# Adding a third list of register-addressed row fetches, issued from the ACT queue, for layer 0 of the ordered GNN path

A Trainium2 kernel in Tile, reviewed for correctness before it was run.

## The reference

~~~python
import numpy as np
import jax
import jax.numpy as jnp
def _softmax(x, axis=-1):
    return jax.nn.softmax(x, axis=axis)
def _gelu(x):
    return jax.nn.gelu(x, approximate=True)
def _silu(x):
    return jax.nn.silu(x)
def _sigmoid(x):
    return jax.nn.sigmoid(x)
def _layernorm(x, axis=-1, eps=1e-05):
    m = jnp.mean(x, axis=axis, keepdims=True)
    v = jnp.var(x, axis=axis, keepdims=True)
    return (x - m) / jnp.sqrt(v + eps)
def _scatter_add(tgt, idx, src, axis=0):
    return tgt.at[idx].add(src)
def _segment_sum(src, seg, n):
    return jax.ops.segment_sum(src, seg, n)
kernel_name = 'mk_gnn_resnorm_d1_gnn_r8_859a8e'
def setup_inputs(seed: int=0):
    np.random.seed(seed)
    _w = jnp.asarray
    def _rec_inputs():
        import jax
        import jax.numpy as jnp
        _gk = jax.random.key(seed)
        x = -0.0003713 + 1 * jax.random.normal(jax.random.fold_in(_gk, 1), (12500, 128), jnp.float32)
        src = jax.random.randint(jax.random.fold_in(_gk, 2), (200000,), 0, 12500, jnp.int32)
        dst = jax.random.randint(jax.random.fold_in(_gk, 3), (200000,), 0, 12500, jnp.int32)
        _o = jnp.argsort(dst, stable=True)
        src = src[_o]
        dst = dst[_o]
        edge_type_8 = jax.random.randint(jax.random.fold_in(_gk, 12), (200000,), 0, 8, jnp.int32)
        return (x, src, dst, edge_type_8)
    x, src, dst, edge_type_8 = _rec_inputs()
    def _L0_gnn_setup():
        import jax, jax.numpy as jnp
        import numpy as np
        N_NODES = 12500
        N_EDGES = 200000
        HIDDEN = 128
        N_REL = 8
        N_BASES = 8
        N_LAYERS = 2
        def _rgcn_conv(x, src, dst, et, basis, comp, root, bias):
            W = jnp.einsum('rb,bio->rio', comp, basis)
            xw = jnp.einsum('ni,rio->nro', x, W)
            msgs = xw[src, et]
            seg = dst * N_REL + et
            summed = jax.ops.segment_sum(msgs, seg, num_segments=N_NODES * N_REL)
            cnt = jax.ops.segment_sum(jnp.ones((msgs.shape[0],), x.dtype), seg, num_segments=N_NODES * N_REL)
            mean = summed / jnp.maximum(cnt, 1.0)[:, None]
            agg = mean.reshape(N_NODES, N_REL, HIDDEN).sum(axis=1)
            return agg + x @ root + bias
        key = jax.random.key(seed)
        ks = jax.random.split(key, 8)
        x = jax.random.normal(ks[0], (N_NODES, HIDDEN), dtype=jnp.float32)
        edge_index = jax.random.randint(ks[1], (2, N_EDGES), 0, N_NODES, dtype=jnp.int64)
        edge_type = jax.random.randint(ks[2], (N_EDGES,), 0, N_REL, dtype=jnp.int64)
        s = 1.0 / np.sqrt(HIDDEN)
        basis = jax.random.normal(ks[3], (N_LAYERS, N_BASES, HIDDEN, HIDDEN), dtype=jnp.float32) * s
        comp = jax.random.normal(ks[4], (N_LAYERS, N_REL, N_BASES), dtype=jnp.float32) * (1.0 / np.sqrt(N_BASES))
        root = jax.random.normal(ks[5], (N_LAYERS, HIDDEN, HIDDEN), dtype=jnp.float32) * s
        bias = jnp.zeros((N_LAYERS, HIDDEN), dtype=jnp.float32)
        return {'x': x, 'edge_index': edge_index, 'edge_type': edge_type, 'basis': basis, 'comp': comp, 'root': root, 'bias': bias}
    _L0_gnn_all = _L0_gnn_setup()
    _L0_gnn_in = {k: v for k, v in _L0_gnn_all.items() if k in ('basis', 'comp', 'root', 'bias')}
    del _L0_gnn_all
    return {'x': x, 'src': src, 'dst': dst, 'edge_type_8': edge_type_8, 'L0_gnn_basis': _L0_gnn_in['basis'], 'L0_gnn_comp': _L0_gnn_in['comp'], 'L0_gnn_root': _L0_gnn_in['root'], 'L0_gnn_bias': _L0_gnn_in['bias']}
def reference(x, src, dst, edge_type_8, L0_gnn_basis, L0_gnn_comp, L0_gnn_root, L0_gnn_bias):
    import jax
    import jax.numpy as jnp
    def _L0_gnn_ref(x, edge_index, edge_type, basis, comp, root, bias):
        import jax, jax.numpy as jnp
        import numpy as np
        N_NODES = 12500
        N_EDGES = 200000
        HIDDEN = 128
        N_REL = 8
        N_BASES = 8
        N_LAYERS = 2
        def _rgcn_conv(x, src, dst, et, basis, comp, root, bias):
            W = jnp.einsum('rb,bio->rio', comp, basis)
            xw = jnp.einsum('ni,rio->nro', x, W)
            msgs = xw[src, et]
            seg = dst * N_REL + et
            summed = jax.ops.segment_sum(msgs, seg, num_segments=N_NODES * N_REL)
            cnt = jax.ops.segment_sum(jnp.ones((msgs.shape[0],), x.dtype), seg, num_segments=N_NODES * N_REL)
            mean = summed / jnp.maximum(cnt, 1.0)[:, None]
            agg = mean.reshape(N_NODES, N_REL, HIDDEN).sum(axis=1)
            return agg + x @ root + bias
        src, dst = (edge_index[0], edge_index[1])
        h = x
        for l in range(N_LAYERS):
            h_new = _rgcn_conv(h, src, dst, edge_type, basis[l], comp[l], root[l], bias[l])
            h_new = jax.nn.relu(h_new)
            h = h_new + h
        return h
    edge_index = jnp.stack([src, dst])
    x = _layernorm(x + _L0_gnn_ref(x, edge_index, edge_type_8, L0_gnn_basis, L0_gnn_comp, L0_gnn_root, L0_gnn_bias), axis=-1)
    return x
_drawn_inputs = setup_inputs
def setup_inputs(seed=0):
    import zlib
    import numpy as np
    out = dict(_drawn_inputs(seed))
    spreads = {'L0_gnn_bias': (0.0, 0.1)}
    factors = {}
    for name, (base, spread) in spreads.items():
        noise = np.random.default_rng([zlib.crc32(name.encode()), seed]).standard_normal(out[name].shape)
        drawn = base * np.exp(spread * noise) if base else spread * noise
        out[name] = jnp.asarray(drawn.astype(out[name].dtype))
    for name, factor in factors.items():
        out[name] = (out[name] * factor).astype(out[name].dtype)
    return out
~~~

## The kernel before

This version passed the check below.

Parts that the change does not touch are left out, as marked.

~~~python
from contextlib import ExitStack
import concourse.bass as bass
import concourse.tile as tile
from concourse import mybir
from concourse.masks import make_identity
from concourse._compat import with_exitstack
F32 = mybir.dt.float32
F16 = mybir.dt.float16
I32 = mybir.dt.int32
U8 = mybir.dt.uint8
BF16 = mybir.dt.bfloat16
AF = mybir.ActivationFunctionType
ALU = mybir.AluOpType
AX = mybir.AxisListType
PSUM = bass.MemoryType.PSUM
DRAM = bass.MemoryType.DRAM
P_MAX = 128
@with_exitstack
def general_path(
    ctx: ExitStack,
    tc: tile.TileContext,
    x: bass.AP,
# ... lines 23 to 30 left out
):
    nc = tc.nc
    P = 128
    N, D = x.shape
    E = src.shape[0]
    L, NB = basis.shape[0], basis.shape[1]
    R = comp.shape[1]
    NT = (N + P - 1) // P
    G = 4
    NACC = 2
    T = -(-E // (P * G)) * G
    NG = T // G
    FULL = E // T
    TAIL = E - FULL * T
    ROWS = NT * P * R
    SPARE = N * R + R
    assert SPARE + P <= ROWS and D == P and FULL == P - 1 and R * NT <= 1024
    const = ctx.enter_context(tc.tile_pool(name="g_const", bufs=1))
    dram = ctx.enter_context(tc.tile_pool(name="g_dram", bufs=1, space=DRAM))
    src_i = const.tile([P, T], I32, name="src_i")
    key_f = const.tile([P, T], F32, name="key_f")
    lo_h = const.tile([P, T], F16, name="lo_h")
    hk_f = const.tile([P, T], F32, name="hk_f")
    pad0 = 96
    with tc.tile_pool(name="g_edges", bufs=1) as ep:
        dst_i = ep.tile([P, T], I32, name="dst_i")
        et_i = ep.tile([P, T], I32, name="et_i")
# ... lines 58 to 62 left out
        ia = ep.tile([P, T], I32, name="ia")
        fa = ep.tile([P, T], F32, name="fa")
        etf = ep.tile([P, T], F32, name="etf")
# ... lines 66 to 70 left out
        ib = ep.tile([P, T], I32, name="ib")
        fb = ep.tile([P, T], F32, name="fb")
# ... lines 73 to 75 left out
    ident = const.tile([P, P], F32, name="ident")
    make_identity(nc, ident)
    jmp = const.tile([P, P], I32, name="jmp")
    nc.gpsimd.iota(jmp, pattern=[[1, P]], base=0, channel_multiplier=-1)
    earlier = const.tile([P, P], F32, name="earlier")
    nc.vector.tensor_scalar(earlier, jmp, 0.0, None, op0=ALU.is_lt)
    lo_io = const.tile([P, P], F16, name="lo_io")
    nc.gpsimd.iota(lo_io, pattern=[[1, P]], base=0, channel_multiplier=0,
                   allow_small_or_imprecise_dtypes=True)
    hk_io = const.tile([P, NT * R], F16, name="hk_io")
    nc.gpsimd.iota(hk_io, pattern=[[1, NT * R]], base=0, channel_multiplier=0,
                   allow_small_or_imprecise_dtypes=True)
    spare = const.tile([P, 1], F32, name="spare")
    nc.gpsimd.iota(spare, pattern=[[0, 1]], base=SPARE, channel_multiplier=1,
                   allow_small_or_imprecise_dtypes=True)
    eps = const.tile([P, 1], F32, name="eps")
    nc.vector.memset(eps, 1e-5)
    FREE = ROWS * D // P
    ZC = FREE // 14
    accs = [[dram.tile([ROWS, D], F32, name=f"acc{l}_{i}") for i in range(NACC)] for l in range(L)]
    h1_d = dram.tile([N, D], F32, name="h1_d")
# ... lines 97 to 101 left out
    w_sb = const.tile([P, L, R + 1, D], F32, name="w_sb")
    bias_sb = const.tile([P, L, D], F32, name="bias_sb")
    x_sb = const.tile([P, NT, D], F32, name="x_sb")
    h1_sb = const.tile([P, NT, D], F32, name="h1_sb")
    inv = const.tile([P, NT * R], F32, name="inv")
    idx = const.tile([P, T], I32, name="idx")
    def weights():
        with tc.tile_pool(name="g_wload", bufs=1) as wp:
            comp_sb = wp.tile([P, L * R * NB], F32, name="comp_sb")
# ... lines 111 to 114 left out
            for l in range(L):
                b_sb = wp.tile([P, NB, D], F32, name="b_sb")
# ... lines 117 to 126 left out
        NF = N // P
# ... lines 128 to 132 left out
    def edges(l, table, cnt):
        AHEAD = 3
        with ExitStack() as es:
            gp = es.enter_context(tc.tile_pool(name=f"g_gp{l}", bufs=AHEAD + 2))
            wk = es.enter_context(tc.tile_pool(name=f"g_wk{l}", bufs=2))
            pk_p = es.enter_context(tc.tile_pool(name=f"g_pk{l}", bufs=3, space=PSUM))
            pa_p = es.enter_context(tc.tile_pool(name=f"g_pa{l}", bufs=3, space=PSUM))
            rows = {}
            def gather(g):
                rows[g] = gp.tile([P, G, D], F32, name="rows")
# ... lines 143 to 149 left out
            for g in range(NG):
                ts = slice(g * G, (g + 1) * G)
                pk = pk_p.tile([P, G, P], F32, name="pk")
# ... lines 153 to 155 left out
                same = wk.tile([P, G, P], F32, name="same", bufs=3)
                nc.vector.tensor_tensor(same, pk, key_f[:, ts].unsqueeze(2).to_broadcast([P, G, P]),
                                        op=ALU.is_equal)
                if l == 0:
                    dup = wk.tile([P, G, P], F32, name="dup")
                    nc.vector.tensor_tensor(dup, same, earlier[:, None, :].to_broadcast([P, G, P]),
                                            op=ALU.mult)
                    n_dup = wk.tile([P, G], F32, name="n_dup")
                    nc.vector.tensor_reduce(n_dup, dup, axis=AX.X, op=ALU.max)
                    off = wk.tile([P, G], F32, name="off")
# ... lines 166 to 168 left out
                    lo1 = wk.tile([P, G, P], F16, name="lo1")
# ... lines 170 to 172 left out
                    hk1 = wk.tile([P, G, NT * R], F16, name="hk1")
# ... lines 174 to 183 left out
                pa = pa_p.tile([P, G, D], F32, name="pa")
                for j in range(G):
                    nc.tensor.matmul(pa[:, j, :], same[:, j, :], xg[:, j, :], start=True, stop=True)
                sums = gp.tile([P, G, D], F32, name="sums")
# ... lines 188 to 196 left out
    def nodes(l, h_sb):
        last = l == L - 1
        with ExitStack() as es:
            sp = es.enter_context(tc.tile_pool(name=f"g_sp{l}", bufs=2))
            wk = es.enter_context(tc.tile_pool(name=f"g_nw{l}", bufs=2))
            pt_p = es.enter_context(tc.tile_pool(name=f"g_pt{l}", bufs=2, space=PSUM))
            po_p = es.enter_context(tc.tile_pool(name=f"g_po{l}", bufs=2, space=PSUM))
            for nt in range(NT):
# ... lines 205 to 207 left out
                for i in range(NACC):
                    si = sp.tile([P, R * D], F32, name=f"s{i}")
# ... lines 210 to 212 left out
                diag = wk.tile([P, R, P], F32, name="diag")
# ... lines 214 to 216 left out
                mT = wk.tile([P, R + 1, P], F32, name="mT")
                for r0 in range(0, R + 1, 4):
                    r1 = min(r0 + 4, R + 1)
                    pt = pt_p.tile([P, 4, P], F32, name=f"pt{r0}", bufs=2)
# ... lines 221 to 228 left out
                po = po_p.tile([P, D], F32, name="po")
                for r in range(R + 1):
                    nc.tensor.matmul(po[:n], mT[:, r, :n], w_sb[:, l, r, :], start=(r == 0), stop=(r == R))
                y = wk.tile([P, D], F32, name="y")
                nc.vector.tensor_add(y[:n], po[:n], bias_sb[:n, l, :])
                h_new = wk.tile([P, D], F32, name="h_new") if last else h1_sb[:, nt, :]
# ... lines 235 to 239 left out
                v = wk.tile([P, D], F32, name="v")
                nc.vector.tensor_add(v[:n], h_new[:n], x_sb[:n, nt, :])
                st = wk.tile([P, nc.vector.BN_STATS_DIM], F32, name="st")
                nc.vector.bn_stats(st[:n], v[:n])
                mv = wk.tile([P, nc.vector.BN_AGGR_DIM], F32, name="mv")
                nc.vector.bn_aggr(mv[:n], st[:n])
                rs = wk.tile([P, 1], F32, name="rs")
                nc.scalar.activation(rs[:n], mv[:n, 1:2], AF.Sqrt, bias=eps[:n])
                nc.vector.reciprocal(rs[:n], rs[:n])
                o = wk.tile([P, D], F32, name="o")
                nc.vector.tensor_scalar(o[:n], v[:n], mv[:n, 0:1], rs[:n], op0=ALU.subtract, op1=ALU.mult)
                nc.scalar.dma_start(out[n0:n0 + n, :], o[:n])
    with tc.tile_pool(name="g_cntp", bufs=1, space=PSUM) as cp:
        cnt = cp.tile([P, 2, 512], F32, name="cnt")
        with tc.tile_pool(name="g_zp", bufs=1) as zp:
            zeros = zp.tile([P, ZC], F32, name="zeros")
            nc.vector.memset(zeros, 0.0)
            for l in range(L):
                zero(l, zeros)
        weights()
        edges(0, x, cnt)
        half = NT * R // 2
        for c in range(2):
            nc.vector.tensor_scalar(inv[:, c * half:(c + 1) * half], cnt[:, c, :half], 1.0, None, op0=ALU.max)
        nc.vector.reciprocal(inv, inv)
    nodes(0, x_sb)
    edges(1, h1_d, None)
    nodes(1, h1_sb)
class Plan:
    def __init__(self, tc, lanes):
        nc = tc.nc
        self.engines = {"PE": nc.tensor, "ACT": nc.scalar, "DVE": nc.vector, "POOL": nc.gpsimd, "SP": nc.sync}
        self.sems = {e: tc.alloc_semaphore(f"s_{e}") for e in self.engines}
        self.lanes = {}
        for kind, n in lanes.items():
            for i in range(n):
                self.sems[kind, i] = tc.alloc_semaphore(f"s_{kind}{i}")
            self.lanes[kind] = [n, 0]
        self.ops = []
        self.count = {p: 0 for p in self.sems}
        self.writer, self.readers = {}, {}
        self.known = {e: {} for e in self.engines}
        self.signals = {e: set() for e in self.engines}
        self.lazy = False
    def mark(self, eng):
        self.signals[eng].add(self.count[eng])
    def add(self, eng, emit, reads=(), writes=(), lane=None, n=1, after=()):
        raw, war = {}, {}
        writes = list(writes) + [c for c in reads if c[0] in self.banks]
        def need(d, op):
            proc, at = self.ops[op][0:2]
            d[proc] = max(d.get(proc, 0), at)
        me = len(self.ops)
        for c in (*reads, *after):
            if c in self.writer:
                need(raw, self.writer[c])
        for c in writes:
            if c in self.writer:
                need(raw, self.writer[c])
            for op in self.readers.get(c, ()):
                need(war, op)
        for c in reads:
            self.readers.setdefault(c, []).append(me)
        for c in writes:
            self.writer[c] = me
            self.readers[c] = []
        if lane is not None:
            k, i = self.lanes[lane]
            proc = (lane, i)
            self.lanes[lane][1] = (i + 1) % k
            if self.count[proc]:
                need(war, self.last[proc])
            step = 16 * n
        else:
            proc, step = eng, 1
            if eng == "PE":
                raw.pop(eng, None)
                war.pop(eng, None)
        known = self.known[eng]
        waits = {}
        for d, exact in ((raw, True), (war, False)):
            for p, at in d.items():
                if known.get(p, 0) >= at or waits.get(p, 0) >= at:
                    continue
                if p in self.signals and (self.lazy or not exact):
                    later = [a for a in self.signals[p] if a >= at]
                    at = min(later) if later else at
                waits[p] = max(at, waits.get(p, 0))
        for p in list(waits):
            for o in waits:
                if o != p and self.seen[o, waits[o]].get(p, 0) >= waits[p]:
                    del waits[p]
                    break
        for p, at in waits.items():
            if p in self.signals:
                self.signals[p].add(at)
            for o, a in self.seen[p, at].items():
                known[o] = max(known.get(o, 0), a)
            known[p] = max(known.get(p, 0), at)
        self.count[proc] += step
        at = self.count[proc]
        self.seen[proc, at] = dict(known)
        if lane is not None:
            self.last[proc] = me
        self.ops.append((proc, at, eng, emit, waits))
    seen = None
    last = None
    banks = ("ps", "py", "po", "pt", "ct")
    def emit(self):
        value = {e: {a: i + 1 for i, a in enumerate(sorted(s))} for e, s in self.signals.items()}
        end = max(i for i, op in enumerate(self.ops) if op[2] == "SP")
        for i, (proc, at, eng, emit, waits) in enumerate(self.ops):
            if i == end:
                self.landed(False)
            for p, a in sorted(waits.items(), key=str):
                self.engines[eng].wait_ge(self.sems[p], value[p][a] if p in value else a)
            ins = emit()
            if proc != eng:
                for x in ins if isinstance(ins, list) else [ins]:
                    x.then_inc(self.sems[proc], 16)
            elif at in value[eng]:
                ins.then_inc(self.sems[eng], 1)
    def landed(self, stores):
        for p in self.last:
            if (p[0] in ("hw", "aq")) == stores:
                self.engines["SP"].wait_ge(self.sems[p], self.count[p])
class Ring:
    def __init__(self, pool, n, shape, dtype, name):
        self.name, self.at = name, 0
        self.tiles = n if pool is None else [pool.tile(shape, dtype, name=f"{name}{i}") for i in range(n)]
    def take(self):
        i = self.at
        self.at = (i + 1) % len(self.tiles)
        return self.tiles[i], (self.name, i)
@with_exitstack
def ordered_path(
    ctx: ExitStack,
    tc: tile.TileContext,
    bad: bass.AP,
    x: bass.AP,
    src: bass.AP,
    dst: bass.AP,
    et: bass.AP,
    basis: bass.AP,
    comp: bass.AP,
    root: bass.AP,
    bias: bass.AP,
    out: bass.AP,
):
    nc = tc.nc
    P = 128
    N, D = x.shape
    E = src.shape[0]
    L, NB = basis.shape[0], basis.shape[1]
    R = comp.shape[1]
    NT = (N + P - 1) // P
    K = P // R
    T = -(-E // P)
    LAST = E - (T - 1) * P
    B = -(-T // P)
    BF = T // P
    TL = T - BF * P
    Q = 8
    NQ = -(-T // Q)
    G = 8
    NG = -(-T // G)
    GB = P // G
    HALO = 48
    C = P + 2 * HALO
    W = P + HALO
    S4 = 4
    AHEAD = 5
    CLOSE = 2
    LATE = 6
    H = R // 2
    S = 8
    GN = P * S
    NX = -(-N // GN)
    HA = 24
    FIRST = 10
    TABLE = 50
    SOLO = 50
    FLAG = 100
    SOON = 16
    DONE = NT - 4
    FULL = NQ - 4
    CAP = 32
    NW = 76
    BU = P // CAP
    NGR = NT // 3
    SIZE = [3] * (NGR - NT % 3) + [4] * (NT % 3)
    FIRST_OF = [sum(SIZE[:g]) for g in range(NGR)]
    NTL = NGR // BU
    TU = 2
    NU = NTL // TU
    GU = TU * BU
    SEG = R * NW // 2
    EVERY = 3
    TURN = 4
    LATER = NT - 6
    FROM = 1
    ROUTED = list(range(FROM + 7 * EVERY // NU + 1, 192, EVERY))
    NR = len(ROUTED)
    SORT = 96
    RC = 16
    SINGLES = [("SP", 0, range(183, NQ * Q - 80, 50)), ("SP", 1, range(95, (NQ - 4) * Q, 72))]
    SINGLE = {(l, t): (i, k) for i, (_, l, ts) in enumerate(SINGLES) for k, t in enumerate(ts)}
    LISTED = (14, NQ - 24)
    assert all(l == 0 or all(t // Q not in ROUTED and t // Q < NQ - 4 for t in ts) for _, l, ts in SINGLES)
    assert len(SINGLE) == sum(len(ts) for _, _, ts in SINGLES)
    assert D == P and R * K == P and B == BF + 1 and 1 < TL and LAST < P and BF % 4 == 0 and Q == G and N % 2 == 0
    assert ROUTED[-1] < NQ - 4 and LATER % TURN == 0 and SORT + NR + 8 < NG - 16
    assert NTL * BU == NGR and NU * TU == NTL and sum(SIZE) == NT and NGR * CAP <= 8 * P
    main = slice(HALO, HALO + P)
    const = ctx.enter_context(tc.tile_pool(name="const", bufs=1))
    dram = ctx.enter_context(tc.tile_pool(name="dram", bufs=1, space=DRAM))
    psum = ctx.enter_context(tc.tile_pool(name="psum", bufs=1, space=PSUM))
    def keep(shape, dtype, name):
        return const.tile(shape, dtype, name=name)
    y_d = dram.tile([N * R, D], F32, name="y_d")
    w_d = dram.tile([L, R * D, D], F32, name="w_d")
    idx = keep([P, B * P], I32, "idx")
    idy = keep([P, B * P], I32, "idy")
    kr = keep([P, B * P], F32, "kr")
    w = keep([P, B * P], F32, "w")
    near = keep([P, B * P], F32, "near")
    pos = keep([P, B, 2 * R], F32, "pos")
    w_sb = keep([P, L, R + 1, D], F32, "w_sb")
    bias_t = keep([P, L], F32, "bias_t")
    eps = keep([P, 1], F32, "eps")
    ones = keep([P, 1], F32, "ones")
    ident = keep([P, P], F32, "ident")
    id_h = keep([P, P], F16, "id_h")
    jmp = keep([P, P], I32, "jmp")
    iota_f = keep([P, 2 * P], F32, "iota_f")
    part = keep([P, 1], I32, "part")
    over = {}
    at = HA * P
    def early(n, dtype, name, cells):
        nonlocal at
        over[name] = (at, at + n, cells)
        at += n
        return lambda arena: arena[:, over[name][0]:over[name][1]].bitcast(dtype)
    eq_f = [early(S4 * 4 * C // 2, F16, f"eq{i}", [("eq", i, s) for s in range(S4)]) for i in range(2)]
    low_f = early(4 * C, I32, "low", ["low"])
    key_f = early(4 * C // 2, F16, "key", ["key"])
    b_f = early(L * NB * D, F32, "b_sb", [("b_sb", l) for l in range(L)])
    src_f = early(B * P, I32, "src_i", [("src", b) for b in range(B)] + [("src", BF, 1), ("pad", "src")])
    tu_f = [early(4 * P, F32, f"tu{i}", [("tu", i)] + [("tu", i, b) for b in range(4)]) for i in range(3)]
    dx_f = early(B * C, I32, "dx", [("dx", b) for b in range(B)] + [("dx", 0, n) for n in (1, 2, 3)]
                 + [("dx", BF, 1), ("pad", "dx")])
    ex_f = early(B * C, I32, "ex", [("ex", b) for b in range(B)] + [("ex", 0, n) for n in (1, 2, 3)]
                 + [("ex", BF, 1), ("pad", "ex")])
    arena = keep([P, max(at, NT * P)], F32, "arena")
    hT = arena[:, :NT * P]
    dx, ex = (f(arena).rearrange("p (b c) -> p b c", b=B) for f in (dx_f, ex_f))
    src_i = src_f(arena).rearrange("p (b c) -> p b c", b=B)
    b_sb = b_f(arena).rearrange("p (l c) -> p l c", l=L)
    key = key_f(arena).rearrange("p (b c) -> p b c", b=4)
    low = low_f(arena).rearrange("p (b c) -> p b c", b=4)
    turns = Ring(None, [f(arena).rearrange("p (b c) -> p b c", b=4) for f in tu_f], None, None, "tu")
    eqs = Ring(None, [f(arena).rearrange("p (s b c) -> p s b c", s=S4, b=4) for f in eq_f], None, None, "eq")
    def h_cells(j):
        return [("h", j)] + [c for a, b, cells in over.values() if a < (j + 1) * P and b > j * P for c in cells]
    room = [NT * P]
    room_c = [c for a, b, cells in over.values() if b > NT * P for c in cells]
    def later_on(n):
        room[0] += n
        assert room[0] <= at
        return arena[:, room[0] - n:room[0]]
    free_at = max(b for n, (a, b, _) in over.items() if n.startswith("tu"))
    free_c = [c for a, b, cells in over.values() if b > free_at for c in cells]
    sort_from, sort_c = free_at, []
    def part_of(n, *cell):
        nonlocal free_at
        free_at += n
        assert free_at <= at
        sort_c.append(cell)
        return arena[:, free_at - n:free_at], cell
    NV = NR * Q
    grp_b = part_of(NV // 2, "grp")
    val_b = part_of(NV * 3, "val")
    oh_b = [part_of((Q + 1) * NGR // 2, "oh", i) for i in range(3)]
    run1_b = part_of((Q + 2) * NGR // 2, "run1")
    run2_b = [part_of(Q * NGR // 2, "run2", i) for i in range(2)]
    fl_b = [part_of(16, "fl", i) for i in range(2)]
    v_at = free_at
    v_b = [part_of(Q * 3 * CAP // 2, "v", i) for i in range(2)]
    h_at = free_at
    left_hot_b = [part_of(Q * P // 2, "left_hot", i) for i in range(2)]
    j_b = part_of(Q * CAP // 2, "j")
    count_b = part_of(Q * NGR, "count")
    rank_b, lv_b, top_b = part_of(Q, "rank"), part_of(Q, "lv"), part_of(Q, "top")
    lo_b = [part_of(CAP // 2, "lo", i) for i in range(2)]
    sc_b = [part_of(2 * CAP, "sc", i) for i in range(2)]
    tri_b, one_b = part_of(P // 2, "tri"), part_of(P // 2, "one")
    zero_b = part_of(P, "zero")
    kept_from = free_at
    left_b, idl_b, wl_b, nodes_b = (part_of(n, c) for n, c in ((4 * NR, "left"), (NR, "idl"), (NR, "wl"), (4, "nodes")))
    ta_b, tb_b = (arena[:, v_at:v_at + NV], "ta"), (arena[:, h_at:h_at + NV], "tb")
    assert NV <= 2 * (Q * 3 * CAP // 2) and NV <= Q * P and NR >= 4
    room_c += sort_c
    comp_sb = keep([P, L * R * NB], F32, "comp_sb")
    first = keep([P, B], F32, "first")
    mine = keep([P, GB], F32, "mine")
    base = keep([P, B, GB // 2, 2], F32, "base")
    small = {n: keep([P, 1], t, n) for n, t in (
        ("nb_i", I32), ("nb_n", F32), ("p_in", I32), ("p_inf", F32), ("p_g", I32), ("p_gf", F32),
        ("p_r", I32), ("p_rf", F32), ("p_b", I32), ("p_bf", F32))}
    pick = keep([P, NB + K], F32, "pick")
    mix = keep([P, L * R], F32, "mix")
    mixer = keep([P, L * R, K], F32, "mixer")
    sel = keep([P, G, K], F32, "sel")
    spread = keep([P, B, GB], F32, "spread")
    rows_r = Ring(const, AHEAD + 2, [P, Q, D], F32, "rows")
    dm_t = keep([P, 2, Q * 2 * P], F32, "dm")
    sT_r = Ring(const, 2, [P, R, G, K], F32, "sT")
    pl_r = Ring(const, 3, [P, 2 * P], F32, "pl")
    ys_r = Ring(const, 4, [P, D], F32, "ys")
    carry_r = Ring(const, 2, [P, P], F32, "carry")
    id_k = keep([P, P], F32, "id_k")
    id_r = keep([P, P], F32, "id_r")
    nfirst = keep([P, B], F32, "nfirst")
    yr_r = Ring(const, 2, [P, R, D], F32, "y_row")
    xg_r = Ring(const, 2, [P, S, D], F32, "x_g")
    wide_r = Ring(const, 2, [P, GN], F32, "wide")
    st_r = Ring(const, 2, [P, S, nc.vector.BN_STATS_DIM + nc.vector.BN_AGGR_DIM + 1], F32, "st")
    bank = psum.tile([P, 4 * P], I32, name="cols")
    cols = bank[:, :P].bitcast(F16)
    key_p = bank[:, P:P + 2 * W].bitcast(F16).rearrange("p (b c) -> p b c", b=4)
    s_b = [(psum.tile([P, 4, P], F32, name=f"s{i}"), ("ps", i)) for i in range(2)]
    y_full = (psum.tile([P, 4, P], F32, name="y"), ("py", 0))
    y_b = [(y_full[0][:, 0, :], y_full[1])]
    po_b = [(psum.tile([P, 4, P], F32, name=f"po{i}"), ("po", i)) for i in range(2)]
    pt_b = (psum.tile([P, 4, P], F32, name="pt"), ("pt", 0))
    ct_b = (psum.tile([P, 4, P], F32, name="ct"), ("ct", 0))
    y_b.append((ct_b[0][:, 0, :], ct_b[1]))
    fails = keep([P, B + 6], F32, "fails")
    fix = keep([P, 3], F32, "fix")
    fix_i = keep([P, 1], I32, "fix_i")
    real = keep([P, B], F32, "real")
    part_f = keep([P, 1], F32, "part_f")
    span = keep([P, B], F32, "span")
    lsp = keep([P, 2], F32, "lsp")
    off = keep([P, B], F32, "off")
    o2 = keep([P, B], F32, "o2")
    nb_f = keep([1, 1], F32, "nb_f")
    hw_b = {e: [keep([P, D], F32, f"hw_{e}{i}") for i in range(2)] for e in {e: 0 for e, _, _ in SINGLES}}
    offs = [keep([P, len(ts)], I32, f"off{i}") for i, (_, _, ts) in enumerate(SINGLES)]
    off_d = [dram.tile([len(ts), P], I32, name=f"off_d{i}") for i, (_, _, ts) in enumerate(SINGLES)]
    by = {"SP": nc.sync, "ACT": nc.scalar}
    regs = {e: [by[e].alloc_register(f"row_{e}{i}") for i in range(RC)] for e in hw_b}
    plan = Plan(tc, {"hw": 8, "aq": 4, "gq": 4, "sr": 8, "ar": 8})
    plan.seen, plan.last = {}, {}
    def vec(emit, reads=(), writes=()):
        plan.add("DVE", emit, reads, writes)
    def act(emit, reads=(), writes=()):
        plan.add("ACT", emit, reads, writes)
    def pe(emit, reads=(), writes=()):
        plan.add("PE", emit, reads, writes)
    def pool(emit, reads=(), writes=()):
        plan.add("POOL", emit, reads, writes)
    def load(out_t, in_t, reads=(), writes=(), q="SP"):
        e = nc.sync if q == "SP" else nc.scalar
        plan.add(q, lambda: e.dma_start(out_t, in_t), reads, writes, lane="hw" if q == "SP" else "aq")
    def copy(out_t, in_t, reads, writes):
        act(lambda: nc.scalar.activation(out_t, in_t, AF.Copy), reads, writes)
    def vcopy(out_t, in_t, reads, writes):
        vec(lambda: nc.vector.tensor_copy(out_t, in_t), reads, writes)
    def in_turn(emits):
        def emit():
            for e in emits:
                last = e()
            return last
        return emit
    rows_g = {}
    def floats(t, n):
        return t[:, n * P:(n + 1) * P]
    mixer_f = mixer.rearrange("p m k -> p (m k)")
    fix_rows, fix_dm = jmp.bitcast(F32), mixer_f
    fix_rows_c, fix_dm_c = ["jmp"], ["mixer"]
    y_done = [("y_d", j) for j in range(NT - 2)] + [("y_d", j, k) for j in (NT - 2, NT - 1) for k in (0, 1)]
    def single_lists(l):
        for i, (_, at_l, ts) in enumerate(SINGLES):
            if at_l != l:
                continue
            ids, name = (idx, "idx") if l == 0 else (idy, "idy")
            n = len(ts)
            blocks_i = range(ts.start // P, ts[-1] // P + 1)
            picked = ids[:, ts.start:ts.start + n * ts.step].rearrange("p (n k) -> p n k", k=ts.step)[:, :, 0]
            vec(lambda i=i, picked=picked: nc.vector.tensor_single_scalar(
                offs[i], picked, 9, op=ALU.logical_shift_left),
                [(name, b) for b in blocks_i], [("offs", i)])
            plan.mark("DVE")
            load(bass.AP(tensor=off_d[i].tensor, offset=off_d[i].offset, ap=[[1, P], [P, n], [1, 1]]),
                 offs[i].unsqueeze(2), [("offs", i)], [("off", i)])
    def single_rows(l, o):
        for i, (e, at_l, ts) in enumerate(SINGLES):
            if at_l != l:
                continue
            t8 = (x if l == 0 else y_d).bitcast(U8)
            for k, t in enumerate(ts):
                for c in range(P // RC):
                    if (t - ts.step - 2 * Q + c * ts.step * RC // P) // Q != o:
                        continue
                    b = hw_b[e][k % 2].bitcast(U8)
# ... lines 646 to 651 left out
                    plan.add(e, emit, [("off", i)] + (y_done if l else []), [("hw_" + e, k % 2, c)],
                             lane="sr" if e == "SP" else "ar", n=RC)
    def single(l, t):
        if (l, t) not in SINGLE:
            return None
        i, k = SINGLE[l, t]
        e = SINGLES[i][0]
        return hw_b[e][k % 2], [("hw_" + e, k % 2, c) for c in range(P // RC)]
    def singles_in(l, i0, i1):
        return [single(l, i) for i in range(i0, i1) if (l, i) in SINGLE]
    def gather(l, q):
        if q >= NQ:
            return
        if l == 1 and q in ROUTED:
# ... lines 666 to 694 left out
        i0, n = q * Q, in_quad(q)
        after = [("done", l)] if q >= NQ - LATE else []
        if q == NQ - 2:
            for h in range(2):
                plan.add("POOL", some(i0 + h * 4, i0 + h * 4 + 4), reads, [cell + (h,)], lane="gq", n=4, after=after)
        elif l == 1 and q == NQ - 1:
            for i in range(n):
                plan.add("POOL", some(i0 + i, i0 + i + 1), reads, [cell + (i,)], lane="gq", n=1, after=after)
# ... lines 703 to 713 left out
    def gathers(l, o):
        if o + AHEAD < NQ - LATE:
            gather(l, o + AHEAD)
        elif NQ - LATE <= o + CLOSE < NQ:
            gather(l, o + CLOSE)
        return o + CLOSE == NQ - 1
    def mixers():
        for op, val, a, f in ((ALU.logical_shift_right, 4, "p_b", "p_bf"), (ALU.bitwise_and, K - 1, "p_r", "p_rf")):
# ... lines 722 to 752 left out
    def load_ends(b0, b1):
        for q, a, t, nm in (("ACT", dst, dx, "dx"), ("SP", et, ex, "ex")):
            load(t[:, b0:min(b1, BF), :], blocks(a, b0, min(b1, BF), -HALO, P + HALO), [],
                 [(nm, b) for b in range(b0, min(b1, BF))], q)
# ... lines 757 to 762 left out
    def start():
        for q, t in (("SP", 0), ("ACT", Q // 2)):
            load(idx[:, t:t + Q // 2], bass.AP(tensor=src.tensor, offset=src.offset + t * P,
                                               ap=[[1, P], [P, Q // 2], [1, 1]]), [], [("idx0", t)], q)
# ... lines 767 to 777 left out
        vec(lambda: nc.vector.tensor_scalar(ident, jmp, 0.0, None, op0=ALU.is_equal), ["jmp"], ["ident"])
        for q, a, t, nm in (("ACT", dst, dx, "dx"), ("SP", et, ex, "ex")):
            load(t[0:1, 0, HALO:], rows(a, 0, 1, 0, P + HALO), [], [(nm, 0, 1)], q)
            load(t[1:113, 0, :], rows(a, 1, 112, -HALO, P + HALO), [], [(nm, 0, 2)], q)
# ... lines 782 to 1066 left out
    def onehot(l, q, g=None):
        if l == 1 and q < FULL and q not in ROUTED:
# ... lines 1069 to 1074 left out
            return
        if q >= NQ and (g is None or g < 0):
            return
        if l == 1 and q in ROUTED:
# ... lines 1079 to 1087 left out
        emits, reads, cells = [], ["cols"], []
        if q < NQ:
            if l == 0:
                t = dm_t[:, q % 4 // 2, :].rearrange("p (b t c) -> p b t c", b=2, t=Q)[:, q % 2]
# ... lines 1092 to 1318 left out
    lo_d = dram.tile([NR, NGR, CAP], F16, name="lo_d")
    sc_d = dram.tile([NR, 2, NGR * CAP], F32, name="sc_d")
# ... lines 1321 to 1499 left out
    HC = 3 * GU * CAP + sum(n > 3 for n in SIZE) * CAP
# ... lines 1501 to 1784 left out
    def add_rows(q, k, opens, last, between_last=None):
# ... lines 1786 to 1794 left out
        def some(i0, i1):
# ... lines 1796 to 1802 left out
            return emit
        if q == NQ - 2:
            for h in range(2):
                pe(some(4 * h, 4 * h + 4), [c + (h,)] + dc + more, [ac, ("done", 1)])
        elif q == NQ - 1:
            m = rows_of(k)
            assert opens and last and k == NT - 1
# ... lines 1810 to 1831 left out
    def last_norm(i):
# ... lines 1833 to 1838 left out
        A, M = nc.vector.BN_STATS_DIM, nc.vector.BN_AGGR_DIM
# ... lines 1840 to 1850 left out
        def scale():
            vec(lambda: nc.vector.tensor_scalar(z, y, t[:, A:A + 1], t[:, A + M:], op0=ALU.subtract, op1=ALU.mult),
                [sc + (i, 1), sc + (i, 3), bc, xc], [xc + (i,)])
            load(out[j * P:j * P + p, :], z, [xc + (i,)], [("out", NX - 1, i)], ("SP", "ACT")[i])
        return turn, stats, one_by, scale
    def norm(n):
# ... lines 1857 to 1860 left out
        A, M = nc.vector.BN_STATS_DIM, nc.vector.BN_AGGR_DIM
# ... lines 1862 to 1890 left out
        def store():
            cut = p // 16 * 16
            for q, p0, p1 in (("SP", 0, cut), ("ACT", cut, p)):
                if p1 > p0:
                    load(in_rows(out, n)[p0:p1], xt[p0:p1, :k, :].rearrange("p s d -> p (s d)"), [xc + (0,)],
# ... lines 1896 to 1901 left out
    def load_flag():
        engines = {"PE": mybir.EngineType.PE, "ACT": mybir.EngineType.Activation, "DVE": mybir.EngineType.DVE,
                   "POOL": mybir.EngineType.Pool, "SP": mybir.EngineType.SP}
        def emit():
            _, (plan.redo,) = nc.values_load_multi_w_load_instructions(
                bad, engines=list(engines.values()), min_val=0, max_val=P_MAX)
        for e in engines:
            plan.add(e, emit if e == "SP" else lambda: None, ["bad"])
    def run(gen, n):
        for _ in range(n):
# ... lines 1912 to 1988 left out
    for o in range(NG - 3):
        if o + CLOSE == NQ - 2:
            gather(0, NQ - 1)
        gathers(0, o)
        means(o)
# ... lines 1994 to 2085 left out
    placed(g - 3)
    onehot(0, NQ, g - 2)
    product(g - 2)
    take_product(g - 2)
# ... lines 2090 to 2092 left out
    placed(g - 2)
    onehot(0, NQ, g)
    onehot(0, NQ, g - 1)
    product(g)
    take_product(g)
# ... lines 2098 to 2126 left out
    def opened_by(q):
        return q == 0 or sup(q - 1) != sup(q), q == NQ - 1 or sup(q + 1) != sup(q)
    for q in range(NQ):
        near_end = q >= FULL
        if q == FLAG:
# ... lines 2132 to 2137 left out
        if opens:
            acc[k] = acc_b[k % 2]
        if q == NQ - 1:
            last_st = st_r.take()
            turn, stats, one_by, scale = zip(*(last_norm(i) for i in range(2)))
# ... lines 2143 to 2152 left out
            break
        if q == NQ - 2:
            first_sums()
        if q == 0:
# ... lines 2157 to 2171 left out
        onehot(1, q + 2)
        if sup(q + 2) != sup(q + 1) and q + 2 < NQ:
            open_block(sup(q + 2))
        route(q, 2)
        if todo:
            todo.pop(0)()
        for i in range(2):
# ... lines 2179 to 2186 left out
            ending.clear()
            if q == NQ - 2:
                if i == 0:
                    add, close_it, carry_on = finish(1, k, True)
# ... lines 2191 to 2216 left out
):
    nc = tc.nc
    flag = ctx.enter_context(tc.tile_pool(name="flag", bufs=1))
    bad = flag.tile([1, 1], I32, name="bad")
    plan = ordered_path(tc, bad, x, src, dst, et, basis, comp, root, bias, out)
    every = [mybir.EngineType.PE, mybir.EngineType.Activation, mybir.EngineType.DVE, mybir.EngineType.Pool,
             mybir.EngineType.SP]
    tc.mark_branch_hint_location("redo", "LikelyTaken", every)
    with tc.tile_critical(sync_engine=mybir.EngineType.Pool):
# ... lines 2226 to 2232 left out
_INS = ["x", "src", "dst", "edge_type_8", "L0_gnn_basis", "L0_gnn_comp", "L0_gnn_root", "L0_gnn_bias"]
_OUTS = [((12500, 128), "float32")]
def kernel(**inputs):
# ... lines 2236 to 2242 left out
    for name in _INS:
        a = _np.ascontiguousarray(inputs[name])
        arrays[f"in_{name}_dram"] = a
        args.append(nc.dram_tensor(f"in_{name}_dram", a.shape, _mybir.dt.from_np(a.dtype), kind="ExternalInput").ap())
    for i, (shape, dtype) in enumerate(_OUTS):
        dt = _mybir.dt.from_np(_np.dtype(dtype))
        args.append(nc.dram_tensor(f"out_{i}_dram", shape, dt, kind="ExternalOutput").ap())
# ... lines 2250 to 2255 left out
~~~

## The change

Most edge rows reach SBUF through indirect gathers issued by the Pool engine, which is a bottleneck of the edge loop. The kernel already takes some edge columns off Pool: it loads row offsets into registers on SP and issues plain row DMAs. This change gives ACT the same job for every 64th layer-0 column from 204 on. It reuses the existing code for the `hw_b` double buffers, offset lists and registers, and the existing `ar` semaphore lanes, so Pool issues fewer gathers.

~~~diff
--- before.py
+++ after.py
@@ -441,9 +441,10 @@
     ROUTED = list(range(FROM + 7 * EVERY // NU + 1, 192, EVERY))
     NR = len(ROUTED)
     SORT = 96
     RC = 16
-    SINGLES = [("SP", 0, range(183, NQ * Q - 80, 50)), ("SP", 1, range(95, (NQ - 4) * Q, 72))]
+    SINGLES = [("SP", 0, range(183, NQ * Q - 80, 50)), ("SP", 1, range(95, (NQ - 4) * Q, 72)),
+               ("ACT", 0, range(204, NQ * Q - 80, 64))]
     SINGLE = {(l, t): (i, k) for i, (_, l, ts) in enumerate(SINGLES) for k, t in enumerate(ts)}
     LISTED = (14, NQ - 24)
     assert all(l == 0 or all(t // Q not in ROUTED and t // Q < NQ - 4 for t in ts) for _, l, ts in SINGLES)
     assert len(SINGLE) == sum(len(ts) for _, _, ts in SINGLES)
~~~

## The check

The check is the build for the chip, then a run in the instruction-level simulator with its race detector on. The run must end, and the outputs must be finite and agree with the reference within bounds. The ways it can end:

A. it passes
B. a data race: two accesses to the same memory (SBUF, PSUM or DRAM) that nothing orders, a PSUM bank conflict among them
C. a semaphore race: a wait that different increments can meet, or an increment or clear that is not ordered with a wait and can change what the wait sees
D. deadlock or hang: instructions wait on each other for ever, whether the build finds the cycle, the simulator stops, or the run times out
E. NaN or inf turns up in an output or on the way
F. wrong values: finite, but they differ from the reference by more than the check allows
G. a read of memory that was never written or still holds another tile's data, or an access out of bounds
H. the build refuses the kernel: no space, an operand or instruction that the hardware rules do not allow, or a check of the builder such as low-precision accumulation
I. the chip stops the program with an error

## The review, before the run

Constants: T = 1563, NQ = 196 and NQ*Q = 1568. The new entry is `range(204, 1488, 64)`, 21 columns from 204 to 1484.

**Asserts and list overlap.** SP layer 0 uses 183 + 50a, always odd. The ACT columns are all even, so no `(0, t)` key repeats and `len(SINGLE)` matches. The ROUTED assert concerns only layer 1.

**Offset list.** `picked` ends at 204 + 21*64 = 1548, inside the 1664 columns of `idx`. It reads blocks 1 to 11, exactly those the SP layer-0 list already reads. `off_d[2]` is [21, 128], which fits its AP.

**First use.** ACT chunks are issued at o = 15 + 8k + c. The first is at o = 15, whereas SP's first is already at o = 14. The ACT list is built in the same `single_lists(0)` call as SP's. ACT's wait on `("off", i)` orders the register loads after the list store.

**Arrival before use.** The last chunk (c = 7) is planned at o = 22 + 8k for quad 25 + 8k, a lead of three. SP column 183 has its last chunk at o = 20 for quad 22, a lead of two, and that version passed.

**Buffer reuse.** Buffer `k % 2` was last read at column t-128, quad t//8 - 16. The first overwrite is planned at t//8 - 10. SP overwrites after about four quads in layer 0, so ACT has more slack. The cells `("hw_ACT", k % 2, c)` give WAR waits on PE and WAW waits on the earlier DMA.

**Semaphores.** `Plan` already allocates eight `ar` lanes. Each operation adds 16*16 = 256, and a lane is reused only after `need(war, self.last[proc])`. There are 168 operations, 21 per lane, so each lane ends at 5376; the SP lanes already reach 12288. `landed(False)` covers `ar`, because it takes every lane outside `hw` and `aq`.

**Deadlock.** Every wait in `Plan.add` names an operation added earlier, and each engine emits in plan order. More work on ACT can cost time but cannot close a cycle.

**Two singles in one quad.** This is new: quads 41 (332, 333), 97 (780, 783), 129 (1033, 1036) and 185 (1483, 1484) each hold one SP and one ACT column. `singles_in` returns a list and `single` is looked up per column, so the helpers handle two. The gather's DMA count must subtract both, in lines not shown. The special tail cases start at quad 190, beyond the last layer-0 single at 185.

**Issuing engine.** `by`, `regs` and the lane choice are already keyed by `e`. The hidden body of `emit` must bind `e` at definition. If it did not, the layer-0 loop would leave `e` at "ACT" for SP's operations too. The defaults in `single_lists` show the author's habit of binding.

**Numerics.** The same 512-byte fp32 rows reach the same matmuls; only the transport differs. Layer 0 reads the input `x`, which nothing writes.

**Space.** `hw_b` gains two [128, 128] F32 tiles (1024 bytes per partition), and `offs` gains 84 bytes. The visible `keep` tiles already total roughly 213,100 bytes per partition, with 76,288 in `arena`. The Trainium skill's SBUF page puts usable space near 208 KiB (212,992 bytes) after descriptor scratch. The earlier version built, so the limit in force must be higher, but the headroom is not visible. Aliasing such as `fix_rows` onto `jmp` suggests space was once tight. PSUM is untouched. ACT needs 16 registers, as SP does.

The least trusted place is SBUF headroom for the new `hw_b` pair, then the hidden lines of `emit` and `gather`. Everything visible is generic over the engine, and its margins are at least those of the passing SP layer-0 list.

A 0.71, B 0.05, C 0.02, D 0.03, E 0.01, F 0.04, G 0.03, H 0.10, I 0.01

Forecast: A

## The result

The version passed the check. It also gave the right result on a Trainium2 chip.

## An earlier try

An earlier version of this change read memory that it had not written, or went out of bounds:

~~~text
RuntimeError: Attempt to read data for DRAM tensor off_d2_161 accessed memory that's uninitialized
~~~

From that version to this one:

~~~diff
--- before.py
+++ after.py
@@ -437,19 +437,19 @@
     EVERY = 3
     TURN = 4
     LATER = NT - 6
     FROM = 1
     ROUTED = list(range(FROM + 7 * EVERY // NU + 1, 192, EVERY))
     NR = len(ROUTED)
     SORT = 96
     RC = 16
     SINGLES = [("SP", 0, range(183, NQ * Q - 80, 50)), ("SP", 1, range(95, (NQ - 4) * Q, 72)),
-               ("ACT", 0, range(188, NQ * Q - 80, 64))]
+               ("ACT", 0, range(204, NQ * Q - 80, 64))]
     SINGLE = {(l, t): (i, k) for i, (_, l, ts) in enumerate(SINGLES) for k, t in enumerate(ts)}
     LISTED = (14, NQ - 24)
     assert all(l == 0 or all(t // Q not in ROUTED and t // Q < NQ - 4 for t in ts) for _, l, ts in SINGLES)
     assert len(SINGLE) == sum(len(ts) for _, _, ts in SINGLES)
     assert D == P and R * K == P and B == BF + 1 and 1 < TL and LAST < P and BF % 4 == 0 and Q == G and N % 2 == 0
     assert ROUTED[-1] < NQ - 4 and LATER % TURN == 0 and SORT + NR + 8 < NG - 16
     assert NTL * BU == NGR and NU * TU == NTL and sum(SIZE) == NT and NGR * CAP <= 8 * P
     main = slice(HALO, HALO + P)
     const = ctx.enter_context(tc.tile_pool(name="const", bufs=1))
~~~

## Why

The change adds only a data entry. Code already keyed by engine turns it into offset lists, ACT register loads and row DMAs. The riskiest place is the first read of the new offset list.

**List before rows.** The list store writes cell `("off", i)`, and each group of row fetches reads it through `plan.add(e, emit, [("off", i)] + (y_done if l else []), ...)`. For that read, `Plan.add` makes a wait only under `if c in self.writer:`. If the fetch is added before the store, the cell has no writer, no wait for the store is made and the planner gives no message. So the order of the `add` calls must be right; the cell name cannot repair it.

The trip of each chunk comes from `(t - ts.step - 2 * Q + c * ts.step * RC // P) // Q`. For t = 204 and step 64, chunk 0 gives (204 - 80) // 8 = 15. For SP's t = 183 and step 50 it gives 117 // 8 = 14. `LISTED = (14, NQ - 24)` evidently sets the trip at which the layer-0 lists are built, although its use is among the lines left out. SP's fetch at 14 already worked in the earlier passing kernel, so 15 comes after the list.

**The earlier try decides this.** It differed only in starting at 188, where chunk 0 falls at (188 - 80) // 8 = 13, one trip too soon. The simulator reported that `off_d2_161` was read while uninitialized. Both ranges have 21 columns and draw on blocks 1 to 11 of `idx`, so neither the size of the list nor its source changed. Chunk 1 of that try falls at 14, so only chunk 0 of the first column was early. By the formula, a start of 192 would also give 14; that was not run.

**Reuse of `hw_b`.** Two buffers alternate over the columns. The previous tenant of column t's buffer is column t - 128, which lies in quad t//8 - 16, and its first overwrite is added at trip t//8 - 10. If the overwrite were added before the old column's reads, those reads would be tied to the new rows and the sums would be wrong. The six-quad gap exceeds SP's layer-0 gap of about four. The cells `("hw_" + e, k % 2, c)` then give the waits.

**Arrival.** The last chunk, c = 7, is added at trip 22 for quad 25 and repeats with the same lead of three. SP's first column has a lead of two.

**Counts.** Each operation issues 16 DMAs and adds 256 to one of eight `ar` lanes. A lane is reused only after `need(war, self.last[proc])`, so a wait for the total cannot be met by the next operation's increments. The final `landed(False)` includes these lanes.

**Two singles in one quad.** Quads 41, 97, 129 and 185 now hold one SP and one ACT column each. `singles_in` returns a list, and the result shows that the gather code left out handles two.

**Space and registers.** The pair of `hw_b` tiles adds 1024 bytes per partition, and ACT takes 16 registers. The build accepted both.

The evidence does not show how much SBUF is left, whether the kernel became faster, or how the omitted `emit` binds its variables beyond the fact that the result is right.

## On a chip

A simulator pass does not by itself settle the real timing of register-addressed DMAs from two queues; this version did give the right result on a Trainium2 chip. Whether ACT's fetches save time is not shown: the Trainium skill's DMA page says that DMAs issued from SP, ACT and Pool share the same 16 engines and that spreading them saves only issue time.

## The review in hindsight

The forecast was right. The step that decided it was "The first is at o = 15, whereas SP's first is already at o = 14", together with the remark that the ACT list is built in the same call as SP's. That comparison separates this version from the earlier try, whose first chunk falls at 13.

One gap is real. "ACT's wait on `("off", i)` orders the register loads after the list store" is right here, because the list is planned first, but the sentence does not say that it depends on that order. `Plan.add` makes no wait for a read of a cell that has no writer yet, as `if c in self.writer:` shows, and `LISTED = (14, NQ - 24)` was never set against the computed trip. The least-trusted place was given to SBUF headroom and G got 0.03, while the first list read, where the earlier try had failed, lay one trip past SP's.

## What to carry to other kernels

Where a hand-made planner derives waits from earlier writers, a consumer planned before its producer gets no wait on that producer. When a new entry joins a table that drives such a schedule, compute the trip of its first consumer and compare it with the trip that builds its input. Then compute the last arrival and the first overwrite against the reads on either side. A change of start or step can move all three.
